# A change to a kernel

A Trainium2 kernel in raw Bass. Each change is traced through the code before it is run; then its result is given, and at the end why.

## The inputs

From the reference program:

~~~python
kernel_name = 'mk_macaron_d1_jaxref_r8_df00b2'
~~~

The reference program's inputs, by name, type and shape:

~~~text
L0_attn_x: float32 [4, 512, 128]
L0_attn_Wq: float32 [128, 128]
L0_attn_Wk: float32 [128, 128]
L0_attn_Wv: float32 [128, 128]
L0_ffn_ln1_g: float32 [128]
L0_ffn_ln1_b: float32 [128]
L0_ffn_ln2_g: float32 [128]
L0_ffn_ln2_b: float32 [128]
L0_ffn_wq: float32 [128, 128]
L0_ffn_bq: float32 [128]
L0_ffn_wk: float32 [128, 128]
L0_ffn_bk: float32 [128]
L0_ffn_wv: float32 [128, 128]
L0_ffn_bv: float32 [128]
L0_ffn_wo: float32 [128, 128]
L0_ffn_bo: float32 [128]
L0_ffn_gate_w: float32 [128, 8]
L0_ffn_gate_b: float32 [8]
L0_ffn_w1: float32 [8, 128, 512]
L0_ffn_b1: float32 [8, 512]
L0_ffn_w2: float32 [8, 512, 128]
L0_ffn_b2: float32 [8, 128]
~~~

## The kernel

This version passes the check below. Parts that the changes do not touch are left out, as marked.

~~~python
from contextlib import ExitStack
import numpy as np
import concourse.bass as bass
from concourse import mybir
F32 = mybir.dt.float32
BF16 = mybir.dt.bfloat16
I32 = mybir.dt.int32
U32 = mybir.dt.uint32
ALU = mybir.AluOpType
ACT = mybir.ActivationFunctionType
AX = mybir.AxisListType
P = 128
B, T = 4, 512
TT = T // P
NT = B * TT
NH, HD = 16, 8
E, F = 8, 512
FC = F // P
EPS = 1e-5
GROUP = 4
GROUPS = NH // GROUP
PARTS = 3
Q_PART = (0, 0, 1, 1, 0, 2)
K_PART = (0, 1, 0, 1, 2, 0)
STACK = len(Q_PART) * HD
SROWS = 2 * STACK
# ... lines 27 to 33 stand in the diff
                  ("g1", 1), ("b1", 1), ("g2", 1), ("b2", 1), ("bq", 1), ("bk", 1), ("iota", E), ("tile", 24)):
# ... lines 35 to 40 stand in the diff
        self.sem, self.n, self.base, self.per = sem, 0, None, 0
    def add(self, ins, by=1):
        ins.then_inc(self.sem, by)
        self.n += by
# ... lines 45 to 47 left out
    def enter(self, i, per):
        self.base, self.per, self.start = i * per, per, self.n
    def leave(self, rounds):
        assert self.n - self.start == self.per, (self.n - self.start, self.per)
        self.n = self.start + rounds * self.per
        self.base = None
# ... lines 54 to 77 left out
def lookahead(k, u, y):
    e = 2 * u + y
    if u < 4:
        return k + 1, (8 + e) // TT, (8 + e) % TT
# ... lines 82 to 101 stand in the diff
        X = sb("X", [P, NT, P])
        U = sb("U", [P, NT, P])
        N = sb("N", [P, NT, P])
        Nb = sb("Nb", [P, TT, P])
        Y = sb("Y", [P, NT, P])
        stats = sb("stats", [P, NT, 6])
        mv = sb("mv", [P, NT, 2])
        rstd = sb("rstd", [P, NT, 1])
# ... lines 110 to 113 left out
        parts = sb("parts", [P, 2, PARTS, T], BF16)
        Vall = sb("Vall", [P, B, TT * NH * VW])
        Qs = [sb(f"Qs{i}", [P, NH, T], BF16) for i in range(2)]
        Ks = [sb(f"Ks{i}", [P, NH // 2, T], BF16) for i in range(2)]
# ... lines 118 to 123 stand in the diff
        oS = sb("oS", [P, 2, T])
        rden = sb("rden", [P, TT, GROUP, 1])
# ... lines 126 to 136 stand in the diff
        mx = sb("mx", [P, NT, 1])
        hot = sb("hot", [P, NT, E])
        cumA = sb("cumA", [P, NT, E])
        cumB = sb("cumB", [P, NT, E])
# ... lines 141 to 146 left out
        ownf = sb("ownf", [P, 24])
        owni = sb("owni", [P, 24], I32)
        AT_p = Pb[:, 0:2, :, :].rearrange("p a b t -> p (a b) t")
        AT_pT = Pb[:, 2:4, :, :].rearrange("p a b t -> p (a b) t")
# ... lines 151 to 156 stand in the diff
        PS = ctx.enter_context(nc.psum_tensor("PS", [P, 8, T], F32))
        def pr(name, rows=P):
# ... lines 159 to 194 stand in the diff
                sp.wait_ge(S["maxT_ready"], n)
# ... lines 196 to 217 stand in the diff
                load_max(mt + 1, 0, 0, 0)
                with sp.Fori(0, 2) as it:
                    for k in range(2 * GROUPS):
                        if k == 0:
                            sp.wait_ge(S["pv_done"], it * (4 * GROUPS) + (2 + layer * 8 * GROUPS))
                            load_stacks(1, it * 2 + 1)
                        if k == GROUPS:
                            sp.wait_ge(S["pv_done"], it * (4 * GROUPS) + (2 + 2 * GROUPS + layer * 8 * GROUPS))
                            load_stacks(0, it * (-2) + 2)
                        kk = k + 1
                        load_max(it * (2 * GROUPS) + (mt + 1 + kk), kk % 2, (kk // GROUPS) % 2, (kk % GROUPS) * GROUP)
# ... lines 229 to 242 stand in the diff
        @block.gpsimd
# ... lines 244 to 265 stand in the diff
                if layer == 0:
                    n += 1
                    inverse_deviations(n)
        @block.tensor
        def _(pe):
            ident = pr("ident")
            mm = nc.tensor.matmul
            pe.wait_ge(S["loaded"], 32)
            pe.wait_ge(S["setup_done"], 1)
            def stage_prep(layer):
                with pe.Fori(0, B) as b:
                    n = b + (1 + layer * B)
                    turned = b + (1 + layer * 2 * B)
                    pe.wait_ge(S["hT_ready"], turned)
                    pe.wait_ge(S["rows_ready"], b + (layer * (2 * B + 1) + 1))
                    for c in range(TT):
                        last = nc.tensor.transpose(PS[:, 0, c * P:(c + 1) * P], Nb[:, c, :], ident)
                    last.then_inc(S["hT_filled"], 1)
                    pe.wait_ge(S["hT_ready"], turned + 1)
                    pe.wait_ge(S["qk_read"], n * 4)
                    mm(PS[:, 1, :], pr("wq"), hT[:, :], start=True, stop=True).then_inc(S["qkv_filled"], 1)
                    mm(PS[:, 2, :], pr("wk"), hT[:, :], start=True, stop=True).then_inc(S["qkv_filled"], 1)
                    pe.wait_ge(S["v_read"], n)
                    for c in range(TT):
                        last = mm(PS[:, 3, c * P:(c + 1) * P], hT[:, c * P:(c + 1) * P], pr("wv"), start=True, stop=True)
                    last.then_inc(S["qkv_filled"], 1)
            def max_scores(slot_, i, h, c):
                return mm(PS[:, slot_, :], Qs[i][0:SROWS, h, c * P:(c + 1) * P], Ks[i][0:SROWS, h // 2, :],
                          start=True, stop=True)
            def max_columns(slot_, buf):
                bank = PS[0:PARTS * GROUP, slot_, :].bitcast(BF16)
                for c in range(TT):
                    last = nc.tensor.transpose(bank[:, c * P:(c + 1) * P],
                                               Mp[:, buf, c, :, :].rearrange("p a j -> p (a j)"), identb[:, :])
                return last
# ... lines 301 to 332 stand in the diff
                        max_scores(s, kk // GROUPS, (kk % GROUPS) * GROUP + h, c).then_inc(S["ring_full"], 1)
                    def values(k, half):
                        i = k // GROUPS
                        w = it * (8 * 2 * GROUPS) + (layer * 32 * 2 * GROUPS // 2 + 8 * k + 4 * half + 4 + 2)
                        pe.wait_ge(S["exp_done"], w)
# ... lines 338 to 344 stand in the diff
                    def head_rows(k):
                        s = fill(("oT", k))
                        pe.wait_ge(S["o_read"], it * (2 * GROUPS) + (layer * 4 * GROUPS + k + 1))
                        for c in range(TT):
                            last = nc.tensor.transpose(PS[:, s, c * P:(c + 1) * P], oS[:, k % 2, c * P:(c + 1) * P], ident)
                        last.then_inc(S["ring_full"], 1)
                    def outputs_T(i):
                        s = fill(("OT", i))
                        pe.wait_ge(S["ring_read"], it * DPER + (read0 + DPRO + DVE_READ["oT", GROUPS * (i + 1) - 1]))
                        for c in range(TT):
                            last = nc.tensor.transpose(PS[:, s, c * P:(c + 1) * P], O[:, c, :], ident)
                        last.then_inc(S["ring_full"], 1)
                    def project(i):
                        s = fill(("wo", i))
                        pe.wait_ge(S["ring_read"], it * DPER + (read0 + DPRO + DVE_READ["OT", i]))
                        for c in range(TT):
                            last = mm(PS[:, s, c * P:(c + 1) * P], OT[:, c * P:(c + 1) * P], pr("wo"), start=True, stop=True)
                        last.then_inc(S["ring_full"], 1)
                    for k in range(2 * GROUPS):
# ... lines 364 to 367 left out
                        for u in range(8):
                            j, half = u % 4, u // 4
                            h = (k % GROUPS) * GROUP + j
                            pe.wait_ge(S["exp_done"], it * (16 * GROUPS) + (layer * 32 * GROUPS + 8 * k + u + 1))
                            for y in range(2):
                                kc = 2 * half + y
                                last = mm(PS[:, 2 + 2 * (u % 2) + y, :], Ks[i][0:SROWS + PARTS, h // 2, kc * P:(kc + 1) * P],
# ... lines 375 to 405 left out
            def stage_routing(layer):
                pe.wait_ge(S["rows_ready"], layer * (2 * B + 1) + B + 1)
                for b in range(B):
                    for c in range(TT):
                        last = nc.tensor.transpose(PS[:, b, c * P:(c + 1) * P], N[:, b * TT + c, :], ident)
                    last.then_inc(S["hT_filled"], 1)
                for b in range(B):
                    pe.wait_ge(S["hT2_ready"], layer * B + b + 1)
                    for c in range(TT):
                        last = mm(PS[:, 4, (b * TT + c) * E:(b * TT + c + 1) * E], hT2[:, b, c * P:(c + 1) * P],
                                  pr("gate_w"), start=True, stop=True)
                last.then_inc(S["logits_full"], 1)
                pe.wait_ge(S["hot_ready"], layer + 1)
                flat = hot[:, :, :].rearrange("p t e -> p (t e)")
# ... lines 420 to 442 stand in the diff
                    pe.wait_ge(S["rows_ready"], b + (B + 2))
                    for c in range(TT):
                        last = nc.tensor.transpose(PS[:, 0, c * P:(c + 1) * P], Nb[:, c, :], ident)
                    last.then_inc(S["hT_filled"], 1)
                    pe.wait_ge(S["hT_ready"], b + (1 + B + 1))
                    mm(PS[:, 1, :], pr("aq"), hT[:, :], start=True, stop=True).then_inc(S["a_qkv_full"], 1)
                    mm(PS[:, 2, :], pr("ak"), hT[:, :], start=True, stop=True).then_inc(S["a_qkv_full"], 1)
                    for c in range(TT):
                        last = mm(PS[:, 3, c * P:(c + 1) * P], hT[:, c * P:(c + 1) * P], pr("av"), start=True, stop=True)
                    last.then_inc(S["a_qkv_full"], 1)
                    pe.wait_ge(S["a_qk_read"], b * 2 + 2)
                    pe.wait_ge(S["a_v_read"], b + 1)
                    for c in range(TT):
                        w = (c + 1) * P
                        mm(PS[:, c, 0:w], AT_q[:, c * P:(c + 1) * P], AT_k[:, 0:w], start=True, stop=True).then_inc(S["a_s_full"], 1)
                    for c in range(TT):
# ... lines 459 to 461 left out
                        for kc in range(c + 1):
                            last = nc.tensor.transpose(PS[:, 4 + c % 2, kc * P:(kc + 1) * P], AT_p[:, c, kc * P:(kc + 1) * P], ident)
                        last.then_inc(S["a_pT_full"], 1)
                    for c in range(TT):
                        pe.wait_ge(S["a_pT_read"], b * TT + (c + 1))
                        for kc in range(c + 1):
                            last = mm(PS[:, c, 0:P], AT_pT[:, c, kc * P:(kc + 1) * P], AT_v[:, kc, :],
                                      start=(kc == 0), stop=(kc == c))
                        last.then_inc(S["a_o_full"], 1)
# ... lines 471 to 478 left out
        def _(act):
            activation = nc.scalar.activation
            act.wait_ge(S["loaded"], 32)
            act.wait_ge(S["setup_done"], 1)
            def stage_prep(layer):
                filled = layer * 3 * B + 1
                with act.Fori(0, B) as b:
# ... lines 486 to 492 stand in the diff
                        activation(full[:, j, :], PS[:, 1 + j, :], ACT.Identity, bias=pr(bias)).then_inc(S["qk_read"], 1)
                        activation(parts[:, j, 0, :], PS[:, 1 + j, :], ACT.Identity, bias=pr(bias)).then_inc(S["qk_read"], 1)
                    for j in range(2):
                        act.wait_ge(S["rests_ready"], n * 2 + (1 + j))
# ... lines 497 to 512 stand in the diff
                            act.wait_ge(S["scores_full"], it * (16 * GROUPS) + (layer * 32 * GROUPS + 8 * k + u + 1))
                            if u % 4 == 0:
                                act.wait_ge(S["pv_done"], it * (4 * GROUPS) + (layer * 8 * GROUPS + 2 * k + half + 1))
                            activation(Pb[:, u, :, :], PS[:, 2 + 2 * (u % 2):4 + 2 * (u % 2), :], ACT.Exp,
                                       scale=float(HD) ** -0.5).then_inc(S["exp_done"], 1)
                            if u == 2 and k:
                                read_heads(k - 1)
                            if u == 6:
                                s = filled(("mT", k + 1))
                                activation(MT[:, (k + 1) % 2, :], PS[0:PARTS * GROUP, s, :].bitcast(BF16)[:, 0:T],
                                           ACT.Copy).then_inc(S["maxT_ready"], 1)
                    read_heads(2 * GROUPS - 1)
            def stage_routing(layer):
                for b in range(B):
# ... lines 527 to 538 stand in the diff
                with act.Fori(0, B) as b:
                    act.wait_ge(S["hT_filled"], b + (2 * B + 2))
                    activation(hT[:, :], PS[:, 0, :], ACT.Copy).then_inc(S["hT_ready"], 1)
                    for j, dst in ((0, AT_q), (1, AT_k)):
                        act.wait_ge(S["a_qkv_full"], b * 3 + (1 + j))
                        activation(dst, PS[:, 1 + j, :], ACT.Copy).then_inc(S["a_qk_read"], 1)
# ... lines 545 to 553 left out
                stage_experts(layer)
                if layer == 0:
                    stage_attention()
        @block.vector
# ... lines 558 to 574 stand in the diff
                for t in range(NT):
                    step.add(v.bn_stats(stats[:, t, :], src[:, t, :]))
                dve.wait_ge(step.sem, step.now())
                for t in range(NT):
                    v.bn_aggr(mv[:, t, :], stats[:, t, :]).then_inc(S["stat_done"], 1)
            stat = {"n": 0}
            def deviations(src):
                statistics(src)
                stat["n"] += 1
                dve.wait_ge(S["stat_done"], NT * stat["n"])
                dve.wait_ge(S["rstd_ready"], stat["n"])
            def row(t, a):
# ... lines 587 to 599 stand in the diff
                    t = bass.ds(b * TT + c, 1)
# ... lines 601 to 610 stand in the diff
                    Vb = Vall[:, bass.ds(b, 1), :].rearrange("p o (c h w) -> p (o c) h w", h=NH, w=VW)
                    v.tensor_tensor(Vb[:, :, :, 0:HD], PS[:, 3, :].rearrange("p (c h d) -> p c h d", c=TT, d=HD),
                                    pr("bv").rearrange("p (h d) -> p h d", d=HD).unsqueeze(1).to_broadcast([P, TT, NH, HD]),
                                    ALU.add).then_inc(S["v_read"], 1)
                    for j in range(2):
                        dve.wait_ge(S["qk_read"], b * 4 + (layer * 4 * B + 4 + 2 * j + 2))
                        v.tensor_tensor(rest[:, j, :], full[:, j, :], parts[:, j, 0, :], ALU.subtract).then_inc(S["rests_ready"], 1)
                    for j in range(2):
                        dve.wait_ge(S["mids_ready"], b * 2 + (layer * 2 * B + 1 + j))
                        v.tensor_tensor(parts[:, j, 2, :], rest[:, j, :], parts[:, j, 1, :], ALU.subtract).then_inc(S["parts_ready"], 1)
                    dve.wait_ge(S["parts_ready"], b * 2 + (layer * 2 * B + 2))
            def stage_heads(layer):
                start = layer * (PRO + 2 * PER)
# ... lines 624 to 648 stand in the diff
                        s = filled(("oT", k))
                        bank = PS[:, s, :].rearrange("p (c j w) -> p c j w", c=TT, j=GROUP)
                        link(dve, step, v.reciprocal(rden[:, :, :, :], bank[:, :, :, HD:HD + 1]))
                        h0 = (k % GROUPS) * GROUP * HD
                        v.tensor_tensor(O[:, :, h0:h0 + GROUP * HD].rearrange("p c (j d) -> p c j d", d=HD),
                                        bank[:, :, :, 0:HD], rden[:, :, :, :].to_broadcast([P, TT, GROUP, HD]),
                                        ALU.mult).then_inc(S["ring_read"], 1)
                    def outputs_T(i):
                        s = filled(("OT", i))
                        v.tensor_copy(OT[:, :], PS[:, s, :]).then_inc(S["ring_read"], 1)
                    def project(i):
# ... lines 660 to 662 left out
                        v.tensor_tensor(tmp[:, :, :], PS[:, s, :].rearrange("p (c d) -> p c d", d=P), bo, ALU.add)\
                            .then_inc(S["ring_read"], 1)
                        dve.wait_ge(S["ring_read"], it * DPER + (read0 + DPRO + DVE_READ["wo", i]))
                        link(dve, step, v.tensor_tensor(Ub, Ub, tmp[:, :, :], ALU.add))
                    for k in range(2 * GROUPS):
                        for u in range(8):
# ... lines 669 to 679 stand in the diff
                                project(0)
                    k = 2 * GROUPS - 1
                    for y in range(8):
                        max_pass(k + 2, y // TT, y % TT)
                    normalise_heads(k)
                    outputs_T(1)
                    project(1)
# ... lines 687 to 692 stand in the diff
                gb = pr("gate_b").unsqueeze(1).to_broadcast([P, NT, E])
                io = pr("iota").unsqueeze(1).to_broadcast([P, NT, E])
                link(dve, step, v.tensor_tensor(L[:, :, :], PS[:, 4, 0:NT * E].rearrange("p (t e) -> p t e", e=E), gb, ALU.add))
# ... lines 696 to 699 left out
                v.tensor_tensor(hot[:, :, :], io, mx[:, :, :].to_broadcast([P, NT, E]), ALU.is_equal).then_inc(S["hot_ready"], 1)
# ... lines 701 to 704 left out
                src, dst, d = cumA, cumB, 1
                while d < NT:
                    step.add(v.tensor_copy(dst[:, 0:d, :], src[:, 0:d, :]))
                    link(dve, step, v.tensor_tensor(dst[:, d:NT, :], src[:, d:NT, :], src[:, 0:NT - d, :], ALU.add))
                    src, dst, d = dst, src, 2 * d
# ... lines 710 to 725 left out
                link(dve, step, v.tensor_tensor(src[:, :, :], src[:, :, :], rank, ALU.add))
                link(dve, step, v.tensor_tensor(src[:, :, :], src[:, :, :], nt[:, :].unsqueeze(1).to_broadcast([P, NT, E]), ALU.add))
                link(dve, step, v.tensor_tensor(src[:, :, :], src[:, :, :], hot[:, :, :], ALU.mult))
# ... lines 729 to 743 stand in the diff
                    link(dve, step, v.tensor_tensor(U[:, t, :], U[:, t, :], Y[:, t, :], ALU.add))
                    v.scalar_tensor_tensor(X[:, t, :].rearrange("p t d -> p (t d)"), U[:, t, :].rearrange("p t d -> p (t d)"), 0.5,
                                           X[:, t, :].rearrange("p t d -> p (t d)"), ALU.mult, ALU.add).then_inc(S["ffn_done"], 1)
                dve.wait_ge(S["ffn_done"], 4 * (layer + 1))
            def stage_attention():
                deviations(X)
                with dve.Fori(0, B) as b:
# ... lines 751 to 754 left out
                    for c in range(TT):
# ... lines 756 to 759 left out
                        v.tensor_scalar(amx[:, c:c + 1], arec[:, c:c + 1], float(P) ** -0.5, None, ALU.mult).then_inc(S["a_max"], 1)
# ... lines 761 to 769 left out
                    dve.sem_inc(S["attn_done"], 1)
# ... lines 771 to 778 left out
def kernel(**inputs):
# ... lines 780 to 799 left out
    experts = np.ascontiguousarray(np.concatenate([
# ... lines 801 to 812 left out
~~~

## The check

Each version is built for the chip and then run in the instruction-level simulator with its race detector on. The run must end, and the outputs must be finite and agree with the reference within bounds. A version can fail by a data race, a semaphore race, a deadlock, NaN or inf, wrong values, a read of memory that it has not written, or a refusal by the build. The simulator fills memory that was never written with NaN and refuses most reads of bytes that still belong to an earlier tile.

## Change 1, to the kernel above

~~~diff
--- before.py
+++ after.py
@@ -27,7 +27,8 @@
 VW = HD + 1
 TILES = NT + E - 1
 TILES += TILES % 2
-LDQK = 2 * 2 * len(Q_PART)
+LDQK = 4
+STORED = 2 * len(Q_PART) * 16
 _AT, _W = {}, 0
 for _name, _n in (("ident", P), ("wq", P), ("wk", P), ("wv", P), ("wo", P), ("aq", P), ("ak", P), ("av", P),
                   ("bv", P), ("bo", P), ("causal", P), ("before", P), ("ones", P), ("gate_w", E), ("gate_b", E),
@@ -35,6 +36,8 @@
     _AT[_name] = (_W, _W + _n)
     _W += _n
 PARAMS = _W
+DEEP = 6
+HALF = DEEP // 2
 EW = F + FC * P + FC + P
 class Tally:
     def __init__(self, sem):
@@ -82,20 +85,20 @@
     return k + 2, (e - 8) // TT, (e - 8) % TT
 RING = ring_entries()
 PER = len(RING)
+RING_BANKS = (0, 1, 7)
 PRO = 16 + 1 + 8
 ORDER = list(RING)
 DVE_READ = {key: sum(o[0] != "mT" for o in ORDER[:r + 1]) for key, r in RING.items()}
 DPER = PER - 2 * GROUPS
 DPRO = PRO - 1
-assert PER % 2 == 0
 def program(nc, x, params, experts, out):
     with ExitStack() as ctx:
         def sb(name, shape, dt=F32):
             return ctx.enter_context(nc.sbuf_tensor(name, shape, dt))
         def sem(name):
             return ctx.enter_context(nc.semaphore(name))
-        q_dram = nc.dram_tensor("q_parts", (B, P, PARTS, T), BF16).ap()
-        k_dram = nc.dram_tensor("k_parts", (B, P, PARTS, T), BF16).ap()
+        q_dram = nc.dram_tensor("q_stacks", (B, NH, STACK, T), BF16).ap()
+        k_dram = nc.dram_tensor("k_stacks", (B, NH, STACK, T), BF16).ap()
         xs_dram = nc.dram_tensor("sorted_in", (TILES * P, P), F32).ap()
         ys_dram = nc.dram_tensor("sorted_out", (TILES * P, P), F32).ap()
         par = sb("par", [P, PARAMS])
@@ -118,6 +121,7 @@
         Vs = [sb(f"Vs{i}", [P, TT, NH, VW]) for i in range(2)]
         M = sb("M", [P, 2, TT, GROUP])
         Mr = sb("Mr", [P, TT, GROUP])
+        zero = sb("zero", [P, TT, GROUP])
         Mp = sb("Mp", [P, 2, TT, PARTS, GROUP], BF16)
         MT = sb("MT", [PARTS * GROUP, 2, T], BF16)
         Pb = sb("Pb", [P, 8, 2, T])
@@ -126,11 +130,10 @@
         O = sb("O", [P, TT, P])
         OT = sb("OT", [P, T])
         tmp = sb("tmp", [P, TT, P])
-        W = [sb(f"W{i}", [P, EW]) for i in range(2)]
-        xt = [sb(f"xt{i}", [P, P]) for i in range(2)]
+        yt = sb("yt", [P, DEEP, P])
+        xt = sb("xt", [P, DEEP, P])
         xT = [sb(f"xT{i}", [P, P]) for i in range(2)]
         mid = [sb(f"mid{i}", [P, FC, P]) for i in range(2)]
-        yt = [sb(f"yt{i}", [P, P]) for i in range(2)]
         identb = sb("identb", [P, P], BF16)
         L = sb("L", [P, NT, E])
         L2 = sb("L2", [P, NT, E])
@@ -151,6 +154,8 @@
         AT_q, AT_k = Pb[:, 4, 0, :], Pb[:, 4, 1, :]
         AT_v = Pb[:, 5, 0, :].rearrange("p (c d) -> p c d", d=P)
         hT2 = Pb[:, 6:8, :, :].rearrange("p a b t -> p (a b) t")
+        flat = Pb[:, :, :, :].rearrange("p a b t -> p (a b t)")
+        W = [flat[:, i * EW:(i + 1) * EW] for i in range(DEEP)]
         amx = sb("amx", [P, TT])
         asum = sb("asum", [P, TT])
         arec = sb("arec", [P, TT])
@@ -159,36 +164,35 @@
             a, b = _AT[name]
             return par[0:rows, a:b]
         S = {n: sem(n) for n in (
-            "loaded", "x_stored", "zeroed", "setup_done", "dve_step", "pool_step",
+            "loaded", "x_stored", "zeros_ready", "zeroed", "stacks_clear", "setup_done", "dve_step", "pool_step",
             "stat_done", "rstd_ready", "rows_ready",
             "hT_filled", "hT_ready", "qkv_filled", "v_read", "qk_read", "mids_ready", "rests_ready", "parts_ready",
             "parts_stored", "qk_loaded0", "qk_loaded1", "v_loaded0", "v_loaded1",
             "ring_full", "ring_read", "maxT_ready", "max_split", "max_loaded",
             "scores_full", "exp_done", "pv_done", "o_read",
             "hT2_ready", "logits_full", "hot_ready", "ranks_full", "slots_ready", "scattered",
-            "w_loaded0", "w_loaded1", "xt_full", "xT_ready", "mid_full", "mid_ready", "y_full", "y_ready",
+            "w_loaded0", "w_loaded1", "w_loaded2", "w_loaded3", "w_loaded4", "w_loaded5", "xt_loaded0", "xt_loaded1", "xt_full", "xT_ready", "mid_full", "mid_ready", "y_full", "y_ready",
             "y_stored0", "y_stored1", "gathered", "ffn_done",
             "a_qkv_full", "a_qk_read", "a_v_read", "a_s_full", "a_max", "a_exp", "a_pT_full", "a_pT_read",
             "a_o_full", "attn_done")}
         def link(eng, tally, ins):
             tally.add(ins)
             eng.wait_ge(tally.sem, tally.now())
+        def ring_bank(n):
+            return RING_BANKS[n % 3]
         block = ctx.enter_context(nc.Block())
         @block.sync
         def _(sp):
             sp.dma_start(par[:, :], params).then_inc(S["loaded"], 16)
             sp.dma_start(X[:, :, :], x.rearrange("(t p) d -> p t d", p=P)).then_inc(S["loaded"], 16)
-            sp.wait_ge(S["setup_done"], 1)
-            sp.dma_start(xs_dram.rearrange("(j p) d -> p j d", p=P)[:, 0:12, :], U[:, 0:12, :]).then_inc(S["zeroed"], 16)
-            sp.dma_start(xs_dram.rearrange("(j p) d -> p j d", p=P)[:, 12:24, :], U[:, 0:12, :]).then_inc(S["zeroed"], 16)
+            sp.wait_ge(S["zeros_ready"], 1)
+            sp.dma_start(xs_dram.rearrange("(j p) d -> p j d", p=P)[:, 0:12, :], N[:, 0:12, :]).then_inc(S["zeroed"], 16)
+            sp.dma_start(xs_dram.rearrange("(j p) d -> p j d", p=P)[:, 12:24, :], N[:, 0:12, :]).then_inc(S["zeroed"], 16)
             def load_stacks(i, b):
-                for src, dst, pick in ((q_dram, Qs[i], Q_PART), (k_dram, Ks[i], K_PART)):
-                    for r in range(2):
-                        for g, part in enumerate(pick):
-                            rows = slice(r * STACK + g * HD, r * STACK + (g + 1) * HD)
-                            v = src[bass.ds(b, 1), :, part, :].rearrange("o (s r d) t -> d s (o r) t", r=2, d=HD)[:, :, r, :]
-                            to = dst[rows, r::2, :] if dst is Qs[i] else dst[rows, :, :]
-                            sp.dma_start(to, v).then_inc(S[f"qk_loaded{i}"], 16)
+                for r in range(2):
+                    for src, to in ((q_dram, Qs[i][r * STACK:(r + 1) * STACK, r::2, :]), (k_dram, Ks[i][r * STACK:(r + 1) * STACK, :, :])):
+                        v = src[bass.ds(b, 1), :, :, :].rearrange("o (s r) m t -> m s (o r) t", r=2)[:, :, r, :]
+                        sp.dma_start(to, v).then_inc(S[f"qk_loaded{i}"], 16)
                 sp.dma_start(Vs[i][:, :, :, :].rearrange("p c h w -> p (c h w)"),
                              Vall[:, bass.ds(b, 1), :].rearrange("p o w -> p (o w)")).then_inc(S[f"v_loaded{i}"], 16)
             def load_max(n, buf, i, h0):
@@ -196,22 +200,29 @@
                 for p in range(PARTS):
                     sp.dma_start(Qs[i][SROWS + p:SROWS + p + 1, h0:h0 + GROUP, :],
                                  MT[p * GROUP:(p + 1) * GROUP, buf, :]).then_inc(S["max_loaded"], 16)
-            def load_tile(j, i):
+            def load_weights(j, i, through=None):
                 e = sp.value_load(owni[0:1, bass.ds(j, 1)], min_val=0, max_val=E - 1)
-                sp.dma_start(W[i][:, :], experts[bass.ds(e, 1), :, :].rearrange("o p w -> p (o w)")).then_inc(S[f"w_loaded{i}"], 16)
-                sp.dma_start(xt[i][:, :], xs_dram[bass.ds(j * P, P), :]).then_inc(S[f"w_loaded{i}"], 16)
-            def store_tile(j, i, ready):
-                sp.wait_ge(S["y_ready"], ready)
-                sp.dma_start(ys_dram[bass.ds(j * P, P), :], yt[i][:, :]).then_inc(S[f"y_stored{i}"], 16)
+                if through is not None:
+                    sp.wait_ge(S["y_ready"], through)
+                sp.dma_start(W[i], experts[bass.ds(e, 1), :, :].rearrange("o p w -> p (o w)")).then_inc(S[f"w_loaded{i}"], 16)
+            def rows_of(dram, j):
+                return dram[bass.ds(j * (HALF * P), HALF * P), :].rearrange("(i p) d -> p i d", p=P)
+            def load_rows(j, half):
+                sp.dma_start(xt[:, half * HALF:(half + 1) * HALF, :], rows_of(xs_dram, j)).then_inc(S[f"xt_loaded{half}"], 16)
+            def store_rows(j, half):
+                sp.dma_start(rows_of(ys_dram, j), yt[:, half * HALF:(half + 1) * HALF, :]).then_inc(S[f"y_stored{half}"], 16)
             for layer in range(2):
                 with sp.Fori(0, B) as b:
                     sp.wait_ge(S["parts_ready"], b * 2 + (2 + layer * 2 * B))
-                    for j, dst in ((0, q_dram), (1, k_dram)):
-                        sp.dma_start(dst[bass.ds(b, 1), :, :, :].rearrange("o p a t -> p (o a) t"),
-                                     parts[:, j, :, :]).then_inc(S["parts_stored"], 16)
-                sp.wait_ge(S["parts_stored"], 32 * (B * (layer + 1) + 1))
+                    for j, dst, pick in ((0, q_dram, Q_PART), (1, k_dram, K_PART)):
+                        for g, part in enumerate(pick):
+                            to = dst[bass.ds(b, 1), :, g * HD:(g + 1) * HD, :].rearrange("o h d t -> (o h) d t")
+                            sp.dma_start(to, parts[:, j, part, :]).then_inc(S["parts_stored"], 16)
+                sp.wait_ge(S["parts_stored"], STORED * (B * (layer + 1) + 1))
                 sp.wait_ge(S["v_read"], B * (layer + 1) + 1)
-                if layer:
+                if layer == 0:
+                    sp.wait_ge(S["stacks_clear"], 1)
+                else:
                     sp.wait_ge(S["ring_full"], layer * (PRO + 2 * PER))
                 load_stacks(0, 0)
                 mt = layer * (1 + 2 * 2 * GROUPS)
@@ -229,14 +240,20 @@
                 sp.wait_ge(S["max_loaded"], 16 * PARTS * (1 + 4 * GROUPS) * (layer + 1))
                 sp.wait_ge(S["slots_ready"], layer + 1)
                 sp.wait_ge(S["scattered"], 16 * NT * (layer + 1))
-                for i in range(2):
-                    load_tile(i, i)
-                with sp.Fori(0, TILES // 2 - 1) as it:
-                    for i in range(2):
-                        store_tile(it * 2 + i, i, it * 2 + (1 + i + layer * TILES))
-                        load_tile(it * 2 + (2 + i), i)
-                for i in range(2):
-                    store_tile(TILES - 2 + i, i, (layer + 1) * TILES - 1 + i)
+                for half in range(2):
+                    load_rows(half, half)
+                    for i in range(half * HALF, (half + 1) * HALF):
+                        load_weights(i, i)
+                rounds = TILES // DEEP
+                with sp.Fori(0, rounds - 1) as it:
+                    for half in range(2):
+                        for i in range(half * HALF, (half + 1) * HALF):
+                            load_weights(it * DEEP + (DEEP + i), i, it * DEEP + (layer * TILES + i + 1))
+                        store_rows(it * 2 + half, half)
+                        load_rows(it * 2 + (2 + half), half)
+                for half in range(2):
+                    sp.wait_ge(S["y_ready"], layer * TILES + TILES - DEEP + HALF * (half + 1))
+                    store_rows((rounds - 1) * 2 + half, half)
             sp.wait_ge(S["ffn_done"], 2 * 4)
             sp.dma_start(out.rearrange("(t p) d -> p t d", p=P), X[:, :, :]).then_inc(S["x_stored"], 16)
             sp.wait_ge(S["x_stored"], 16)
@@ -244,22 +261,46 @@
         def _(pool):
             step = Tally(S["pool_step"])
             link(pool, step, nc.gpsimd.memset(nhalf[:, :], -0.5))
+            link(pool, step, nc.gpsimd.memset(zero[:, :, :], 0.0))
+            link(pool, step, nc.gpsimd.memset(N[:, :, :], 0.0))
+            pool.sem_inc(S["zeros_ready"], 1)
+            for i in range(2):
+                link(pool, step, nc.gpsimd.memset(Qs[i][:, :, :].bitcast(F32), 0.0))
+            link(pool, step, nc.gpsimd.memset(Vall[:, :, :], 1.0))
+            pool.sem_inc(S["stacks_clear"], 1)
             def inverse_deviations(n):
                 pool.wait_ge(S["stat_done"], NT * n)
                 link(pool, step, nc.gpsimd.tensor_scalar(rstd[:, :, 0], mv[:, :, 1], EPS, 1.0, ALU.add, ALU.mult))
                 nc.gpsimd.tensor_tensor(rstd[:, :, 0], rstd[:, :, 0], nhalf[:, :], ALU.pow).then_inc(S["rstd_ready"], 1)
+            def split_max(buf, ring_read):
+                m, part = M[:, buf, :, :], Mp[:, buf, :, :, :]
+                pool.wait_ge(S["ring_read"], ring_read)
+                link(pool, step, nc.gpsimd.tensor_tensor(part[:, :, 0, :], m, zero[:, :, :], ALU.add))
+                link(pool, step, nc.gpsimd.tensor_tensor(Mr[:, :, :], m, part[:, :, 0, :], ALU.subtract))
+                link(pool, step, nc.gpsimd.tensor_tensor(part[:, :, 1, :], Mr[:, :, :], zero[:, :, :], ALU.add))
+                nc.gpsimd.tensor_tensor(part[:, :, 2, :], Mr[:, :, :], part[:, :, 1, :], ALU.subtract).then_inc(S["max_split"], 1)
             n = 0
             for layer in range(2):
-                for _ in range(3):
+                for _ in range(2):
                     n += 1
                     inverse_deviations(n)
+                read0 = layer * (DPRO + 2 * DPER)
+                split_max(0, read0 + 16)
+                with pool.Fori(0, 2) as it:
+                    step.enter(it, 2 * GROUPS * 3)
+                    for k in range(2 * GROUPS):
+                        last = lookahead(k, 3, 1)
+                        split_max((k + 1) % 2, it * DPER + (read0 + DPRO + DVE_READ[("max",) + last]))
+                step.leave(2)
+                n += 1
+                inverse_deviations(n)
                 pool.wait_ge(S["zeroed"], 32)
                 pool.wait_ge(S["slots_ready"], layer + 1)
                 for t in range(NT):
                     nc.gpsimd.indirect_dma_start(xs_dram, bass.IndirectOffsetOnAxis(slot[:, t:t + 1], 0),
                                                  N[:, t, :], None).then_inc(S["scattered"], 16)
                 for i in range(2):
-                    pool.wait_ge(S[f"y_stored{i}"], 16 * (TILES // 2 * (layer + 1) + 1))
+                    pool.wait_ge(S[f"y_stored{i}"], 16 * (TILES // DEEP * (layer + 1) + 1))
                 for t in range(NT):
                     nc.gpsimd.indirect_dma_start(Y[:, t, :], None, ys_dram,
                                                  bass.IndirectOffsetOnAxis(slot[:, t:t + 1], 0)).then_inc(S["gathered"], 16)
@@ -301,32 +342,31 @@
             def stage_heads(layer):
                 start = layer * (PRO + 2 * PER)
                 splits = layer * (1 + 2 * 2 * GROUPS)
-                r0 = PRO % 2
                 read0 = layer * (DPRO + 2 * DPER)
                 pe.wait_ge(S["qk_loaded0"], layer * 3 * 16 * LDQK + 16 * LDQK)
                 for e in range(16):
-                    if e >= 2:
-                        pe.wait_ge(S["ring_read"], read0 + e - 1)
-                    max_scores(e % 2, 0, e // TT, e % TT).then_inc(S["ring_full"], 1)
-                pe.wait_ge(S["ring_read"], read0 + 15)
+                    if e >= 3:
+                        pe.wait_ge(S["ring_read"], read0 + e - 2)
+                    max_scores(ring_bank(e), 0, e // TT, e % TT).then_inc(S["ring_full"], 1)
+                pe.wait_ge(S["ring_read"], read0 + 14)
                 pe.wait_ge(S["max_split"], splits + 1)
-                max_columns(0, 0).then_inc(S["ring_full"], 1)
+                max_columns(ring_bank(16), 0).then_inc(S["ring_full"], 1)
                 for e in range(8):
-                    if e == 1:
+                    if e == 2:
                         pe.wait_ge(S["maxT_ready"], splits + 1)
                     else:
-                        pe.wait_ge(S["ring_read"], read0 + 16 + max(e - 1, 0))
-                    max_scores((17 + e) % 2, 0, GROUP + e // TT, e % TT).then_inc(S["ring_full"], 1)
+                        pe.wait_ge(S["ring_read"], read0 + 15 + e if e < 2 else read0 + 14 + e)
+                    max_scores(ring_bank(17 + e), 0, GROUP + e // TT, e % TT).then_inc(S["ring_full"], 1)
                 with pe.Fori(0, 2) as it:
                     def fill(key):
                         r = RING[key]
-                        before = ORDER[r - 2]
-                        if r >= 2 and before[0] == "mT":
+                        before = ORDER[r - 3]
+                        if r >= 3 and before[0] == "mT":
                             pe.wait_ge(S["maxT_ready"], it * (2 * GROUPS) + (splits + 1 + before[1]))
                         else:
-                            n = DVE_READ[before] if r >= 2 else r - 1
+                            n = DVE_READ[before] if r >= 3 else 0
                             pe.wait_ge(S["ring_read"], it * DPER + (read0 + DPRO + n))
-                        return (r0 + r) % 2
+                        return ring_bank(PRO + r)
                     def max_pass(k, h, c):
                         kk = k % (2 * GROUPS)
                         s = fill(("max", k, h, c))
@@ -338,7 +378,7 @@
                         for y in range(2):
                             for j in range(GROUP):
                                 h = (k % GROUPS) * GROUP + j
-                                last = mm(PS[32 * j:32 * j + VW, 6 + k % 2, :], Vs[i][:, 2 * half + y, h, :],
+                                last = mm(PS[32 * j:32 * j + VW, 6, :], Vs[i][:, 2 * half + y, h, :],
                                           Pb[:, 4 * half + j, y, :], start=(half == 0 and y == 0),
                                           stop=(half == 1 and y == 1))
                         last.then_inc(S["pv_done"], 1)
@@ -420,23 +460,31 @@
                 mm(PS[:, 5, 0:P], pr("before"), flat, start=True, stop=True)
                 mm(PS[:, 5, P:2 * P], pr("ones"), flat, start=True, stop=True).then_inc(S["ranks_full"], 1)
             def stage_experts(layer):
-                done = layer * TILES
-                with pe.Fori(0, TILES // 2) as it:
-                    for i in range(2):
-                        pe.wait_ge(S[f"w_loaded{i}"], it * 32 + (layer * TILES // 2 * 32 + 32))
-                        nc.tensor.transpose(PS[:, i, 0:P], xt[i][:, :], ident).then_inc(S["xt_full"], 1)
-                    for i in range(2):
-                        pe.wait_ge(S["xT_ready"], it * 2 + (done + i + 1))
+                done, rounds = layer * TILES, TILES // DEEP
+                with pe.Fori(0, rounds) as it:
+                    def turn(i):
+                        if i % HALF == 0:
+                            pe.wait_ge(S[f"xt_loaded{i // HALF}"], it * 16 + (layer * rounds * 16 + 16))
+                        nc.tensor.transpose(PS[:, i % 2, 0:P], xt[:, i, :], ident).then_inc(S["xt_full"], 1)
+                    def result(i):
+                        pe.wait_ge(S["mid_ready"], it * DEEP + (done + i + 1))
                         for c in range(FC):
-                            last = mm(PS[:, 2 + i, c * P:(c + 1) * P], W[i][:, c * P:(c + 1) * P], xT[i][:, :],
+                            last = mm(PS[:, 4 + i % 2, 0:P], mid[i % 2][:, c, :], W[i][:, F + c * P:F + (c + 1) * P],
+                                      start=(c == 0), stop=(c == FC - 1))
+                        last.then_inc(S["y_full"], 1)
+                    turn(0)
+                    for i in range(DEEP):
+                        if i < DEEP - 1:
+                            turn(i + 1)
+                        pe.wait_ge(S[f"w_loaded{i}"], it * 16 + (layer * rounds * 16 + 16))
+                        pe.wait_ge(S["xT_ready"], it * DEEP + (done + i + 1))
+                        for c in range(FC):
+                            last = mm(PS[:, 2 + i % 2, c * P:(c + 1) * P], W[i][:, c * P:(c + 1) * P], xT[i % 2][:, :],
                                       start=True, stop=True)
                         last.then_inc(S["mid_full"], 1)
-                    for i in range(2):
-                        pe.wait_ge(S["mid_ready"], it * 2 + (done + i + 1))
-                        for c in range(FC):
-                            last = mm(PS[:, 4 + i, 0:P], mid[i][:, c, :], W[i][:, F + c * P:F + (c + 1) * P],
-                                      start=(c == 0), stop=(c == FC - 1))
-                        last.then_inc(S["y_full"], 1)
+                        if i:
+                            result(i - 1)
+                    result(DEEP - 1)
             def stage_attention():
                 with pe.Fori(0, B) as b:
                     pe.wait_ge(S["attn_done"], b + 1)
@@ -486,7 +534,7 @@
                     n = b + (1 + layer * B)
                     act.wait_ge(S["hT_filled"], b + (1 + filled))
                     activation(hT[:, :], PS[:, 0, :], ACT.Identity, bias=pr("b1"), scale=pr("g1")).then_inc(S["hT_ready"], 1)
-                    act.wait_ge(S["parts_stored"], n * 32)
+                    act.wait_ge(S["parts_stored"], n * STORED)
                     act.wait_ge(S["rests_ready"], n * 2)
                     for j, bias in ((0, "bq"), (1, "bk")):
                         act.wait_ge(S["qkv_filled"], b * 3 + (layer * 3 * B + 1 + j))
@@ -497,16 +545,15 @@
                         activation(parts[:, j, 1, :], rest[:, j, :], ACT.Copy).then_inc(S["mids_ready"], 1)
             def stage_heads(layer):
                 start = layer * (PRO + 2 * PER)
-                r0 = PRO % 2
                 act.wait_ge(S["ring_full"], start + 17)
-                activation(MT[:, 0, :], PS[0:PARTS * GROUP, 0, :].bitcast(BF16)[:, 0:T], ACT.Copy).then_inc(S["maxT_ready"], 1)
+                activation(MT[:, 0, :], PS[0:PARTS * GROUP, ring_bank(16), :].bitcast(BF16)[:, 0:T], ACT.Copy).then_inc(S["maxT_ready"], 1)
                 with act.Fori(0, 2) as it:
                     def filled(key):
                         act.wait_ge(S["ring_full"], it * PER + (start + PRO + RING[key] + 1))
-                        return (r0 + RING[key]) % 2
+                        return ring_bank(PRO + RING[key])
                     def read_heads(k):
                         act.wait_ge(S["pv_done"], it * (4 * GROUPS) + (layer * 8 * GROUPS + 2 * k + 2 + 2))
-                        activation(oS[:, k % 2, :], PS[:, 6 + k % 2, :], ACT.Copy).then_inc(S["o_read"], 1)
+                        activation(oS[:, k % 2, :], PS[:, 6, :], ACT.Copy).then_inc(S["o_read"], 1)
                     for k in range(2 * GROUPS):
                         for u in range(8):
                             half = u // 4
@@ -527,12 +574,11 @@
                     act.wait_ge(S["hT_filled"], layer * (3 * B) + B + b + 2)
                     activation(hT2[:, b, :], PS[:, b, :], ACT.Identity, bias=pr("b2"), scale=pr("g2")).then_inc(S["hT2_ready"], 1)
             def stage_experts(layer):
-                done = layer * TILES
-                with act.Fori(0, TILES // 2) as it:
-                    for i in range(2):
-                        act.wait_ge(S["mid_full"], it * 2 + (done + i + 1))
+                with act.Fori(0, TILES // DEEP) as it:
+                    for i in range(DEEP):
+                        act.wait_ge(S["mid_full"], it * DEEP + (layer * TILES + i + 1))
                         for c in range(FC):
-                            last = activation(mid[i][:, c, :], PS[:, 2 + i, c * P:(c + 1) * P], ACT.Relu,
+                            last = activation(mid[i % 2][:, c, :], PS[:, 2 + i % 2, c * P:(c + 1) * P], ACT.Relu,
                                               bias=W[i][:, 2 * F + c:2 * F + c + 1])
                         last.then_inc(S["mid_ready"], 1)
             def stage_attention():
@@ -558,17 +604,13 @@
         def _(dve):
             v = nc.vector
             step = Tally(S["dve_step"])
+            v.memset(PS[:, 6, :], 0.0)
             for i in range(2):
-                v.memset(Qs[i][:, :, :], 0.0)
-                v.memset(Ks[i][:, :, :], 1.0)
-            v.memset(Vall[:, :, :], 1.0)
-            v.memset(U[:, :, :], 0.0)
-            for k in range(2):
-                v.memset(PS[:, 6 + k, :], 0.0)
+                v.memset(Ks[i][SROWS:P, :, :], 1.0)
             dve.wait_ge(S["loaded"], 32)
             link(dve, step, v.tensor_copy(identb[:, :], pr("ident")))
             for name, n in (("pv_done", 2), ("exp_done", 2), ("hT_ready", 1), ("hT_filled", 1), ("qk_read", 4),
-                            ("v_read", 1), ("rests_ready", 2), ("attn_done", 1), ("parts_stored", 32),
+                            ("v_read", 1), ("rests_ready", 2), ("attn_done", 1), ("parts_stored", STORED),
                             ("y_stored0", 16), ("y_stored1", 16), ("setup_done", 1)):
                 dve.sem_inc(S[name], n)
             def statistics(src):
@@ -587,13 +629,9 @@
                 return a[:, t, :].rearrange("p o d -> p (o d)")
             def normalise(dst, src):
                 deviations(src)
-                with dve.Fori(0, B) as b:
-                    for c in range(TT):
-                        t = bass.ds(b * TT + c, 1)
-                        v.tensor_scalar(row(t, dst), row(t, src), row(t, mv)[:, 0:1], row(t, rstd),
-                                        ALU.subtract, ALU.mult).then_inc(S["dve_step"], 1)
-                step.n += NT
-                dve.wait_ge(S["dve_step"], step.n)
+                for t in range(NT):
+                    last = v.tensor_scalar(dst[:, t, :], src[:, t, :], mv[:, t, 0:1], rstd[:, t, :], ALU.subtract, ALU.mult)
+                link(dve, step, last)
             def batch_rows(b, src, turned):
                 dve.wait_ge(S["hT_filled"], turned)
                 for c in range(TT):
@@ -601,10 +639,10 @@
                     last = v.tensor_scalar(Nb[:, c, :], row(t, src), row(t, mv)[:, 0:1], row(t, rstd), ALU.subtract, ALU.mult)
                 last.then_inc(S["rows_ready"], 1)
             def stage_prep(layer):
-                if layer == 0:
-                    dve.wait_ge(S["zeroed"], 32)
                 normalise(U, X)
                 deviations(U)
+                if layer == 0:
+                    dve.wait_ge(S["stacks_clear"], 1)
                 with dve.Fori(0, B) as b:
                     batch_rows(b, U, b + (layer * 3 * B + 1))
                     dve.wait_ge(S["qkv_filled"], b * 3 + (layer * 3 * B + 3))
@@ -624,25 +662,17 @@
                 read0 = layer * (DPRO + 2 * DPER)
                 def row_max(slot_, buf, h, c):
                     v.tensor_reduce(M[:, buf, c, h:h + 1], PS[:, slot_, :], AX.X, ALU.max, negate=True).then_inc(S["ring_read"], 1)
-                def split_max(buf, ring_read):
-                    m = M[:, buf, :, :]
-                    dve.wait_ge(S["ring_read"], ring_read)
-                    link(dve, step, v.tensor_copy(Mp[:, buf, :, 0, :], m))
-                    link(dve, step, v.tensor_tensor(Mr[:, :, :], m, Mp[:, buf, :, 0, :], ALU.subtract))
-                    link(dve, step, v.tensor_copy(Mp[:, buf, :, 1, :], Mr[:, :, :]))
-                    v.tensor_tensor(Mp[:, buf, :, 2, :], Mr[:, :, :], Mp[:, buf, :, 1, :], ALU.subtract).then_inc(S["max_split"], 1)
                 for e in range(16):
                     dve.wait_ge(S["ring_full"], start + e + 1)
-                    row_max(e % 2, 0, e // TT, e % TT)
-                split_max(0, read0 + 16)
+                    row_max(ring_bank(e), 0, e // TT, e % TT)
                 for e in range(8):
                     dve.wait_ge(S["ring_full"], start + 17 + e + 1)
-                    row_max((17 + e) % 2, 1, e // TT, e % TT)
+                    row_max(ring_bank(17 + e), 1, e // TT, e % TT)
                 with dve.Fori(0, 2) as it:
-                    step.enter(it, 2 * GROUPS * (3 + 1) + 2)
+                    step.enter(it, 2 * GROUPS + 2)
                     def filled(key):
                         dve.wait_ge(S["ring_full"], it * PER + (start + PRO + RING[key] + 1))
-                        return (PRO + RING[key]) % 2
+                        return ring_bank(PRO + RING[key])
                     def max_pass(k, h, c):
                         row_max(filled(("max", k, h, c)), k % 2, h, c)
                     def normalise_heads(k):
@@ -669,11 +699,8 @@
                             if k < 2 * GROUPS - 1 or u < 4:
                                 for y in range(2):
                                     max_pass(*lookahead(k, u, y))
-                            if u == 3:
-                                last = lookahead(k, 3, 1)
-                                split_max((k + 1) % 2, it * DPER + (read0 + DPRO + DVE_READ[("max",) + last]))
-                                if k:
-                                    normalise_heads(k - 1)
+                            if u == 3 and k:
+                                normalise_heads(k - 1)
                             if u == 6 and k == GROUPS:
                                 outputs_T(0)
                             if u == 7 and k == GROUPS:
@@ -687,6 +714,8 @@
                 step.leave(2)
             def stage_routing(layer):
                 dve.wait_ge(S["ring_read"], (layer + 1) * (DPRO + 2 * DPER))
+                if layer == 0:
+                    dve.wait_ge(S["zeroed"], 32)
                 normalise(N, U)
                 dve.sem_inc(S["rows_ready"], 1)
                 dve.wait_ge(S["logits_full"], layer + 1)
@@ -729,15 +758,23 @@
                 link(dve, step, v.tensor_reduce(slotf[:, :], src[:, :, :], AX.X, ALU.add))
                 v.tensor_copy(slot[:, :], slotf[:, :]).then_inc(S["slots_ready"], 1)
             def stage_experts(layer):
-                done = layer * TILES
-                with dve.Fori(0, TILES // 2) as it:
-                    for i in range(2):
-                        dve.wait_ge(S["xt_full"], it * 2 + (done + i + 1))
-                        v.tensor_scalar(xT[i][:, :], PS[:, i, 0:P], pr("g2"), pr("b2"), ALU.mult, ALU.add).then_inc(S["xT_ready"], 1)
-                    for i in range(2):
-                        dve.wait_ge(S["y_full"], it * 2 + (done + i + 1))
-                        dve.wait_ge(S[f"y_stored{i}"], it * 16 + (layer * TILES // 2 * 16 + 16))
-                        v.tensor_tensor(yt[i][:, :], PS[:, 4 + i, 0:P], W[i][:, 2 * F + FC:EW], ALU.add).then_inc(S["y_ready"], 1)
+                done, rounds = layer * TILES, TILES // DEEP
+                with dve.Fori(0, rounds) as it:
+                    def turned(i):
+                        dve.wait_ge(S["xt_full"], it * DEEP + (done + i + 1))
+                        v.tensor_scalar(xT[i % 2][:, :], PS[:, i % 2, 0:P], pr("g2"), pr("b2"), ALU.mult, ALU.add).then_inc(S["xT_ready"], 1)
+                    def result(i):
+                        if i % HALF == 0:
+                            dve.wait_ge(S[f"y_stored{i // HALF}"], it * 16 + (layer * rounds * 16 + 16))
+                        dve.wait_ge(S["y_full"], it * DEEP + (done + i + 1))
+                        v.tensor_tensor(yt[:, i, :], PS[:, 4 + i % 2, 0:P], W[i][:, 2 * F + FC:EW], ALU.add).then_inc(S["y_ready"], 1)
+                    turned(0)
+                    for i in range(DEEP):
+                        if i < DEEP - 1:
+                            turned(i + 1)
+                        if i:
+                            result(i - 1)
+                    result(DEEP - 1)
                 dve.wait_ge(S["gathered"], 16 * NT * (layer + 1))
                 for b in range(B):
                     t = slice(b * TT, (b + 1) * TT)
~~~

### Trace

1. Hunks in order.
 - Constants: `LDQK = 4`, `STORED = 192`, `DEEP = 6`, `HALF = 3`, `RING_BANKS = (0, 1, 7)`; the evenness assert goes.
 - DRAM: q and k are stored as 48-row stacks per head.
 - Tiles: `zero` is new, `xt` and `yt` become six slots each, and W becomes six views of `Pb`.
 - Semaphores: `zeros_ready`, `stacks_clear`, `w_loaded0..5`, `xt_loaded0/1`.
 - SP: zeroing from N, 12 part stores per batch, 4 stack loads, expert traffic in half-groups of three.
 - Pool: memsets and `split_max`.
 - PE/ACT/DVE heads: three-bank ring, PV only in bank 6.
 - PE/ACT/DVE experts: skewed loop over six tiles, banks 0 to 5.
 - DVE setup and prep: fewer memsets, `normalise` unrolled, the `zeroed` wait moved to routing.

2. Sizes. TILES = 16+8-1 = 23, rounded to 24, so rounds = 4. EW = 512+512+4+128 = 1156, and six give 6936 of the 8192 elements per partition in `Pb`. W[5] spans 5780 to 6935 and overlaps `hT2` from 6144. The weight loads follow `slots_ready`; DVE reaches it after `logits_full`, whose matmuls read `hT2`. The alias closes. SBUF use falls: two W buffers (9248 bytes) go, while xt and yt grow from 2048 to 12288 bytes (+10240) and `zero` adds 64, a net growth near 1 KiB. The total cannot be formed from the printed lines.

3. Setup. Does anything read a stack row not written? The loads fill Ks rows 0 to 95 for all eight slots; DVE's `v.memset(Ks[i][SROWS:P, :, :], 1.0)` fills 96 to 127, disjoint. Qs is zeroed by Pool, and SP waits `stacks_clear` before layer 0's load. Vall gets ones from Pool, and DVE waits `stacks_clear` before writing V. N is zeroed before `zeros_ready`, and DVE waits `zeroed` 32 before `normalise(N, U)`. All these are linked before the plain `sem_inc`.

4. Part stores. Twelve DMAs of 16 give 192 per batch, equal to STORED; ACT waits `n * STORED` with one seeded unit. Heads times HD is 16*8 = 128 rows, matching `parts[:, j, part, :]`. The destination has one more dimension than the source. The unchanged `load_max` also copies a [4, T] source to [1, 4, T], so that form is accepted by dma_start. Stack loads: four DMAs of 16 match `16 * LDQK`.

5. Ring prologue. Entry e≥3 reuses the bank of e-3 and waits read0+e-2, which covers that read. Entry 16 uses bank 1, last used by 13, and waits 14 reads. Entry 17 (e=0) needs read 14, count 15; e=1 needs count 16; e=2 follows mT and waits `maxT_ready`; e=3 needs the read of 17, count 17 = 14+3. In the loop `fill` uses ORDER[r-3]; for r<3 it waits for all DVE reads of the previous trip, so a PER not divisible by 3 does no harm at the wrap.

6. Does PV in one bank overwrite an unread head? `values(k, 0)` waits exp_done 8k+4 plus the seeded 2, so exp u=3 of k is done. ACT runs `read_heads(k - 1)` after u=2 and before u=3. ScalarE is strict FIFO, so bank 6 has been read. For the second trip, `read_heads(7)` precedes its exps. Closed.

7. `split_max` on Pool. Can DVE overwrite M[k%2] before Pool has read it? DVE writes it for k+2 from u=4 of k, after waiting ring_full for an entry later than mT k. PE issued mT k after max_split, hence after Pool's read. Pool's tally counts three links for each of eight k, equal to `2 * GROUPS * 3`. DVE's count becomes 8+2. Both agree.

8. Expert loads. W[i] is reloaded after `y_ready` reaches it*6+layer*24+i+1: DVE has read the bias, and y_full and mid_ready put the PE and ACT reads before that. `load_rows` and `store_rows` follow the third such wait of the half. Row groups reach j = 7, and 8*384 = 3072 = 24*128. yt reuse waits y_stored at i=0 and i=3, and 16*(4*(layer+1)+1) is the right total for the gather.

9. Expert banks 0 to 3. turn(2) writes bank 0 after PE waited xT_ready 1, so turned(0) has read it. mid(i) writes bank 2+i%2 after result(i-2) waited mid_ready i-1. xT and mid reuse close the same way through xt_full and mid_full, since PE matmuls complete in program order.

10. Banks 4 and 5: does PE result(i) come after DVE result(i-2), which reads the same bank? PE has no wait on y_ready. The only DVE signal is xT_ready. PE order at trip i: turn(i+1), wait xT_ready i+1, mid(i), result(i-1). DVE order at trip i: turned(i+1), result(i-1).
 - PE result(2), in trip 3, has waited for turned(3). DVE issues turned(3) in its trip 2, after result(0) in trip 1. VectorE is a strict FIFO and result(0) lies ahead. Closed.
 - PE result(4), in trip 5, has waited for turned(5), DVE trip 4, after result(2) in trip 3. Closed.
 - PE result(5), after the loop, has no turned(6) to wait for. Its last xT_ready wait is again turned(5), at value 6. DVE trip 4 is turned(5), then result(3). So DVE result(3), which reads `PS[:, 4 + i % 2, 0:P]` with i=3, bank 5, comes after the signal PE has.

11. Does another wait cover result(5)? `pe.wait_ge(S["mid_ready"], it * DEEP + (done + i + 1))` is met by ACT, which waits only mid_full. w_loaded5 and xt_loaded1 of this round depend on the previous round's y_ready. None involves result(3) of this round. DVE may moreover sit in result(3) on `y_stored1`, a DMA completion, from round 1 on, while PE proceeds. In round 0 the pair is equally unordered. PE's result(5) `start=True` write and DVE's result(3) read touch the same partitions and columns of bank 5. The Trainium skill's PSUM page states that a TensorE write and a VectorE access in one bank and quadrant at once is a collision, and that nothing arbitrates.

12. Across rounds: result(0) of the next round waits for turned(1), which follows DVE result(4) and result(5), so the wrap is ordered. The hole is only the last tile of each group of six.

13. No deadlock shows in the expert loop: SP's round `it` needs only y_ready of round `it`, and DVE's result(3) needs y_stored1 of round it-1. The ring, the stacks and the aliases close. What remains is the missing order between PE result(5) and DVE result(3) on PSUM bank 5, present in the first expert round of layer 0. It exists in the semaphore graph whatever the usual timing, so the race detector is expected to report it before any value is compared.

Verdict before the run: it fails with a data race (chance of passing: 8 in 100).

### Result

The version failed with a data race.

~~~text
PsumBankConflict: PSUM bank conflict (core 0): PE WRITE(PS) and the earlier DVE READ(PS) both use PSUM bank 5, partitions 0-31, and nothing orders them: the earlier instruction is DVE instruction #538 and engine PE is only synchronized with DVE instructions through #537.
Prior Instruction I-6443 : DVE TensorTensor wait:S[y_full]>=R[DVE_tmp_6425] out=[dt.float32@yt_set+384:[[768, 128], [1, 128]]] in=[dt.float32@PS_set+2560:[[4096, 128], [1, 128]], dt.float32@Pb_set+4496:[[8192, 128], [1, 128]]] op=AluOpType.add  update:S[y_ready]++1
Current Instruction I-2896 :  PE Matmult wait:S[mid_ready]>=R[PE_tmp_2883] out=[dt.float32@PS_set+2560:[[4096, 128], [1, 128]]] in=[dt.float32@Pb_set+6292:[[8192, 128], [1, 128]], dt.float32@mid1_set:[[512, 128], [1, 128]]] start_tensor_calc=True stop_tensor_calc=False tile_size=(128, 128) tile_position=(0, 0) 
~~~

## Trying a fix

Steps 10 and 11 found this fault. DVE #538, I-6443, is `result(3)`: it writes `yt` at 384 = 3*128 and reads bank 5. PE I-2896 is `result(5)`, W[5]'s 6292 = 5780+512. PE's knowledge ends at #537, `turned(5)`; only a `y_ready` wait supplies the order.

~~~diff
--- before.py
+++ after.py
@@ -485,4 +485,5 @@
                         if i:
                             result(i - 1)
+                    pe.wait_ge(S["y_ready"], it * DEEP + (done + DEEP - 2))
                     result(DEEP - 1)
             def stage_attention():
~~~

`result(3)` is the fourth `y_ready` increment of its round, and `DEEP - 2` is 4, so bank 5 is read before PE overwrites it. DVE reaches `result(3)` without needing PE's `result(5)`; its `y_stored1` wait rests on the previous round only, so no cycle forms. All increments come from DVE in order. Later rounds, the attention stage, layer 1 and the values lie beyond the point reached, and a second fault may show there. Chance of passing: 77 in 100.

The patched version passed the check.

The run confirms that ordering `result(5)` after `result(3)` removes the report and that no second fault shows in the simulator; the patched version was not run on a chip. The patch cures the fault and gives up only the freedom of `result(5)`, and of what PE issues after it, to start before `result(3)` is done. The cause's "only a `y_ready` wait supplies the order" is too strong: DVE could also run `result(3)` before `turned(5)`. That `turned(5)` is #537 is read from DVE's order.

## Why change 1 failed

The deciding rule, in the message and the Trainium skill's PSUM page, is that two engines on one bank and quadrant must be ordered. A chip can be harmed: nothing there arbitrates, a collision corrupts the read, and a late DVE would read tile 5's sums as tile 3's (not run). Before the change, each trip wrote each result bank once, and the next trip's `xT_ready` followed DVE's earlier results.

The trace in hindsight. The forecast was right. Steps 10 and 11 decided it, down to the tile pair and the bank.

Step 2 is false in "xt and yt grow from 2048 to 12288 bytes (+10240)" and "a net growth near 1 KiB". Two tiles of 6·128·4 = 3072 bytes make 6144, a growth of 4096. With `zero` at 64 and 9248 bytes of W gone, these buffers shrink by 5088 bytes.

Step 7's place of mT k in the ring rests on left-out lines.

The patched version's pass settles, for the simulator, the doubts about the three-bank ring, the single PV bank, the Pool split, the `Pb` aliases and the part stores, which it leaves unchanged.

To carry over. When a loop is skewed so that one engine's reuse of a PSUM bank is ordered only by another stage's semaphore, check the peeled last iteration too: count which reader results its last met wait really covers.
